# A change to a kernel

A Trainium2 kernel in Tile for eight cores. Each change is traced through the code before it is run; then its result is given, and at the end why.

## The inputs

From the reference program:

~~~python
kernel_name = 'mk_conv_preact_d1_conv_nchw768_fd60a1'
_drawn_inputs = setup_float32
def setup_float32(seed: int = 0):
    np.random.seed(seed)
    _w = jnp.asarray
    def _rec_inputs():
        import jax
        import jax.numpy as jnp
        _gk = jax.random.key(0)
        x = -0.0001538 + 1 * jax.random.normal(jax.random.fold_in(_gk, 1), (8, 768, 32, 32), jnp.float32)
        return x
    x = _rec_inputs()
    def _L0_conv_setup():
        import jax, jax.numpy as jnp
        import numpy as np
        N_HEADS = 12
        D_EMBED = 768
        D_HEAD = D_EMBED // N_HEADS
        key = jax.random.key(0)
        k1, k2, k3, k4, k5 = jax.random.split(key, 5)
        b, c, h, w = (8, D_EMBED, 32, 32)
        scale = 1.0 / np.sqrt(D_EMBED)
        return {'x': jax.random.normal(k1, (b, c, h, w), dtype=jnp.float32), 'in_proj_w': jax.random.normal(k2, (3 * D_EMBED, D_EMBED), dtype=jnp.float32) * scale, 'in_proj_b': jax.random.normal(k3, (3 * D_EMBED,), dtype=jnp.float32) * 0.02, 'out_proj_w': jax.random.normal(k4, (D_EMBED, D_EMBED), dtype=jnp.float32) * scale, 'out_proj_b': jax.random.normal(k5, (D_EMBED,), dtype=jnp.float32) * 0.02}
    _L0_conv_all = _L0_conv_setup()
    _L0_conv_in = {k: v for k, v in _L0_conv_all.items() if k in ('in_proj_w', 'in_proj_b', 'out_proj_w', 'out_proj_b', )}
    del _L0_conv_all
    return {
        "x": x,
        "L0_conv_in_proj_w": _L0_conv_in["in_proj_w"],
        "L0_conv_in_proj_b": _L0_conv_in["in_proj_b"],
        "L0_conv_out_proj_w": _L0_conv_in["out_proj_w"],
        "L0_conv_out_proj_b": _L0_conv_in["out_proj_b"],
    }
def setup_float32(seed=0):
    import zlib
    import numpy as np
    out = dict(_drawn_inputs(seed))
    spreads = {}
    factors = {'L0_conv_in_proj_b': 2.841, 'L0_conv_out_proj_b': 2.783}
    for name, (base, spread) in spreads.items():
        noise = np.random.default_rng([zlib.crc32(name.encode()), seed]).standard_normal(out[name].shape)
        drawn = base * np.exp(spread * noise) if base else spread * noise
        out[name] = jnp.asarray(drawn.astype(out[name].dtype))
    for name, factor in factors.items():
        out[name] = (out[name] * factor).astype(out[name].dtype)
    return out
def setup_inputs():
    return {k: jnp.asarray(v).astype(jnp.bfloat16) for k, v in setup_float32(0).items()}
~~~

## The kernel

This version passes the check below.

~~~python
from collections import deque
import concourse.bass as bass
from concourse import mybir
from concourse.libnrt import (
    PhysicalAddress,
    get_dma_mask_from_physical,
    logical_to_physical_core_id,
)
from concourse.masks import make_identity
F32 = mybir.dt.float32
BF16 = mybir.dt.bfloat16
AF = mybir.ActivationFunctionType
ALU = mybir.AluOpType
ET = mybir.EngineType
AX = mybir.AxisListType
NB, C, S = 8, 768, 1024
NCT = 6
NH, HD = 12, 64
NHP = 6
NKT = 8
QC = 256
NQC = S // QC
NU = 4
RING = 6
EPS = 1e-5
GC = C // 32
SAFE = 2.0**60
SQ_J = (2, 4, 5)
DVE_J = (0, 1, 3)
NWARM = (16, 2, 8)
ORDER = """k0 q00 k1 q10 k2 q20 v00 v10 v20 v30 k3 q30 k4 q40 k5 q50 v01 v11 v21 v31 q01 q11 q21 q31 q41 q51"""
WREADY = (0.0, 3.0, 10.0, 17.0)
FLIPS = {}
def input_shard_spec():
    return {}
def kernel(tc, ins, outs):
    nc = tc.nc
    x_d = ins["x"]
    w_in = ins["L0_conv_in_proj_w"]
    b_in = ins["L0_conv_in_proj_b"]
    w_out = ins["L0_conv_out_proj_w"]
    b_out = ins["L0_conv_out_proj_b"]
    out = outs[0]
    const = tc.sbuf_pool(name="const", bufs=1)
    with (
        const as const,
        tc.sbuf_pool(name="pring", bufs=RING) as pring,
        tc.sbuf_pool(name="work", bufs=2) as work,
        tc.tile_pool(name="recvd", bufs=1, space=bass.MemoryType.DRAM) as dpool,
        tc.psum_pool(name="psum", bufs=4) as psum,
    ):
        xt = const.tile([128, NCT, S], BF16, name="xt")
        xn = const.tile([128, NCT, S], BF16, name="xn")
        wt = const.tile([128, NCT, 3 * C], BF16, name="wt")
        wot = const.tile([128, NHP, NCT, 128], BF16, name="wot")
        kt = const.tile([128, NHP, S], BF16, name="kt")
        raw = const.tile([128, 14, C], BF16, name="raw")
        flag_r = const.tile([128, 7, 2 + QC], BF16, name="flag_r")
        qt = const.tile([128, NHP, S], BF16, name="qt")
        va = const.tile([128, NKT, NH, HD + 1], BF16, name="va")
        ident = const.tile([128, 128], BF16, name="ident")
        member = const.tile([32, C], BF16, name="member")
        same = const.tile([128, NCT, 3, 128], F32, name="same")
        bias_b = const.tile([24, 128], BF16, name="bias_b")
        bias = const.tile([128, 24], F32, name="bias")
        stats = const.tile([128, NCT, 2, 6], F32, name="stats")
        pst = const.tile([128, NCT, 2], F32, name="pst")
        gst = const.tile([128, NCT, 2], F32, name="gst")
        gsb = const.tile([128, NCT], F32, name="gsb")
        rstd = const.tile([128, NCT], F32, name="rstd")
        mhalf = const.tile([128, NCT], F32, name="mhalf")
        nbias = const.tile([128, NCT], F32, name="nbias")
        junk = const.tile([128, 512], BF16, name="junk")
        nc.vector.memset(junk[:], 1.0)
        nc.vector.memset(mhalf[:], -0.5)
        rall = const.tile([128, NQC * NHP, 4], F32, name="rall")
        pid = nc.scalar.partition_id()
        x_v = x_d.rearrange("b (j p) h w -> b p j (h w)", p=128)
        for j in range(NCT):
            nc.scalar.dma_start(out=xt[:, j, :], in_=x_v[bass.ds(pid, 1), :, j, :].rearrange("b p s -> (b p) s"))
        for o0 in (C, 0, 2 * C):
            for j in range(NCT):
                nc.sync.dma_start_transpose(out=wt[:, j, o0 : o0 + C], in_=w_in[o0 : o0 + C, j * 128 : (j + 1) * 128])
        for hp in range(NHP):
            nc.sync.dma_start_transpose(out=wot[:, hp, :, :].rearrange("p j o -> p (j o)"),
                                        in_=w_out[:, hp * 128 : (hp + 1) * 128])
        nc.gpsimd.dma_start(out=bias_b[0:18, :], in_=b_in.rearrange("(t p) -> t p", p=128))
        nc.gpsimd.dma_start(out=bias_b[18:24, :], in_=b_out.rearrange("(t p) -> t p", p=128))
        nc.gpsimd.memset(member[:], 1.0)
        nc.gpsimd.affine_select(out=member[:], in_=member[:], pattern=[[1, C]], compare_op=ALU.is_ge,
                                fill=0.0, base=0, channel_multiplier=-GC)
        nc.gpsimd.affine_select(out=member[:], in_=member[:], pattern=[[-1, C]], compare_op=ALU.is_ge,
                                fill=0.0, base=GC - 1, channel_multiplier=GC)
        make_identity(nc, ident[:])
        nc.gpsimd.memset(va[:, :, :, HD : HD + 1], 1.0)
        rows = (slice(0, 64), slice(64, 128))
        sync = mybir.DependencyInfo(mybir.DependencyClass.Sync, mybir.DependencyReason.DATA)
        def mm2(ks, a, lhsT, rhs, first, last):
            yield from passes(((0, ks), (1, ks)), a, lhsT, rhs, lambda p, k: p == 0 and first(k),
                              lambda p, k: p == 1 and last(k))
        def passes(seq, a, lhsT, rhs, first, last):
            fin = []
            was = None
            for p, ks in seq:
                if was is not None:
                    yield
                if was not in (None, p):
                    n = nc.tensor.nop()
                    for m in fin:
                        tc.add_manual_dep(n.ins, m.ins.name, sync, reason="row tiles swap banks")
                was = p
                for k in ks:
                    fin = []
                    for r in range(2):
                        b = r ^ p
                        fin.append(nc.tensor.matmul(a(k, b), lhsT=lhsT(k, r, b), rhs=rhs(k, r, b),
                                                    start=first(p, k), stop=last(p, k)))
        def mm6(a, n, lhsT, rhs):
            yield from mm2(range(NCT), lambda k, b: a[:, b, 0:n], lhsT, rhs, lambda k: k == 0, lambda k: k == NCT - 1)
        turns = [0]
        def turn():
            turns[0] += 1
            return {"tag": f"ps{turns[0] % 4}", "bufs": 1}
        def acc_tile():
            return psum.tile([128, 2, 512], F32, name="acc", **turn())
        def acc_tile_b():
            return psum.tile([128, 2, 1024], BF16, name="accb", **turn())
        def channel_stats(j):
            for h in range(2):
                nc.vector.bn_stats(stats[:, j, h, :], xt[:, j, h * 512 : (h + 1) * 512])
            nc.vector.bn_aggr(pst[:, j, :], stats[:, j, :, :].rearrange("p a b -> p (a b)"))
            nc.vector.scalar_tensor_tensor(pst[:, j, 1:2], pst[:, j, 0:1], pst[:, j, 0:1], pst[:, j, 1:2], ALU.mult, ALU.add)
        def group_stats(g, j):
            for i in range(max(j - 1, 0), min(j + 2, NCT)):
                nc.tensor.matmul(g[:, i, :], lhsT=same[:, j, i - j + 1, :], rhs=pst[:, j, :],
                                 start=j == 0 and i == 0, stop=j == NCT - 1 and i == NCT - 1)
        def group_scales(g):
            nc.vector.tensor_copy(gst[:], g[:])
            nc.vector.scalar_tensor_tensor(gsb[:], gst[:, :, 0], -1.0, gst[:, :, 0], ALU.mult, ALU.mult)
            nc.vector.scalar_tensor_tensor(gsb[:], gst[:, :, 1], EPS, gsb[:], ALU.add, ALU.add)
            nc.gpsimd.tensor_tensor(rstd[:], gsb[:], mhalf[:], ALU.pow)
            nc.vector.scalar_tensor_tensor(nbias[:], gst[:, :, 0], -1.0, rstd[:], ALU.mult, ALU.mult)
        def proj_k(hp):
            a = acc_tile()
            yield from mm6(a, 512,
                lambda j, r, b: wt[rows[r], j, C + hp * 128 : C + (hp + 1) * 128],
                lambda j, r, b: xn[rows[r], j, b * 512 : (b + 1) * 512])
            nc.vector.tensor_scalar(kt[:, hp, :], a[:].rearrange("p b s -> p (b s)"), bias[:, 6 + hp : 7 + hp], None, ALU.add)
        def proj_q(hp, half):
            a = acc_tile()
            s0 = half * 512
            yield from mm6(a, QC,
                lambda j, r, b: wt[rows[r], j, hp * 128 : (hp + 1) * 128],
                lambda j, r, b: xn[rows[r], j, s0 + b * QC : s0 + (b + 1) * QC])
            nc.vector.tensor_scalar(qt[:, hp, s0 : s0 + 512].rearrange("p (b s) -> p b s", b=2), a[:, :, 0:QC],
                                    bias[:, hp : hp + 1], None, ALU.add)
        def proj_v(st, half):
            a = acc_tile()
            o0 = 2 * C + half * 384
            yield from mm6(a, 384,
                lambda j, r, b: xn[rows[r], j, (st + b) * 128 : (st + b + 1) * 128],
                lambda j, r, b: wt[rows[r], j, o0 : o0 + 384])
            nc.vector.tensor_copy(va[:, st : st + 2, half * 6 : half * 6 + 6, 0:HD],
                                  a[:, :, 0:384].rearrange("p b (h d) -> p b h d", d=HD))
        ptiles = {}
        def score_unit(step, u):
            c, hp = step
            if u == 0:
                ptiles[step] = pring.tile([128, NU, 2, 2 * QC], BF16, name="pt", tag="pt")
            s = psum.tile([128, 2, 512], F32, name="sc", **turn())
            for k in range(2):
                for h in range(2):
                    nc.tensor.matmul(
                        s[:, h, k * QC : (k + 1) * QC],
                        lhsT=kt[rows[h], hp, (2 * u + k) * 128 : (2 * u + k + 1) * 128],
                        rhs=qt[rows[h], hp, c * QC : (c + 1) * QC], start=True, stop=True)
            nc.scalar.activation(ptiles[step][:, u, :, :], s[:, :, :], AF.Exp, scale=0.125)
        o_t = {}
        def av(step):
            c, hp = step
            if c not in o_t:
                o_t[c] = work.tile([128, 2, C], BF16, name="o_t", tag="o_t", bufs=NQC)
            p = ptiles.pop(step)
            a = acc_tile()
            early = NKT - 2 if step == (NQC - 1, NHP - 1) else NKT
            k1 = [(h, k) for h in range(2) for k in range(early)]
            k2 = [(h, k) for h in range(2) for k in range(early, NKT)]
            seq = ((0, k1), (1, k1), (1, k2), (0, k2)) if k2 else ((0, k1), (1, k1))
            yield from passes(seq,
                lambda i, b: a[:, b, i[0] * 65 : (i[0] + 1) * 65],
                lambda i, r, b: p[rows[r], i[1] // 2, i[0], (i[1] % 2) * QC + b * 128 : (i[1] % 2) * QC + (b + 1) * 128],
                lambda i, r, b: va[rows[r], i[1], 2 * hp + i[0], :],
                lambda q, i: q == 0 and i == (0, 0), lambda q, i: q == seq[-1][0] and i == seq[-1][1][-1])
            av4 = a[:, :, 0:130].rearrange("p q (h d) -> p q h d", d=65)
            rr = rall[:, c * NHP + hp, :].rearrange("p (q h) -> p q h", q=2)
            nc.vector.reciprocal(rr, av4[:, :, :, 64])
            if c == 0 and not coll:
                nc.vector.tensor_copy(gate[:], rall[:, c * NHP + hp, 0:1])
                open_collective(0)
            nc.vector.tensor_tensor(
                o_t[c][:, :, hp * 128 : (hp + 1) * 128].rearrange("p q (h d) -> p q h d", d=HD),
                av4[:, :, :, 0:64], rr.unsqueeze(3).to_broadcast([128, 2, 2, 64]), ALU.mult)
        ot_t = {}
        ot_last = []
        def otrans(c, hps):
            if c not in ot_t:
                ot_t[c] = work.tile([128, NHP, QC], BF16, name="ot_t", tag="ot_t")
            a = acc_tile_b()
            for k, hp in enumerate(hps):
                for q in range(2):
                    for r in range(2):
                        col = (k * 2 + q) * 64
                        nc.tensor.transpose(
                            a[:, r, col : col + 64], o_t[c][rows[r], q, hp * 128 : (hp + 1) * 128], ident[rows[r], rows[r]])
            for k, hp in enumerate(hps):
                ot_last[:] = [nc.vector.tensor_scalar(
                    ot_t[c][:, hp, :].rearrange("p (q r s) -> p r q s", q=2, r=2),
                    a[:, :, k * 128 : (k + 1) * 128].rearrange("p r (q s) -> p r q s", q=2),
                    bias[:, 12 + hp : 13 + hp], None, ALU.add)]
        y_t = {}
        def new_y(c):
            y_t[c] = work.tile([128, 2 + NCT * QC], BF16, name="y_t", tag="y_t")
        order = []
        def after(a, b):
            tc.add_manual_dep(a.ins, b.ins.name, sync, reason="order on the engine")
        def outproj(c, jp):
            if jp == 0:
                new_y(c)
            a = acc_tile()
            yield from mm6(a, QC,
                lambda hp, r, b: wot[rows[r], hp, 2 * jp + b, :],
                lambda hp, r, b: ot_t[c][rows[r], hp, :])
            emit_y(c, jp, a)
        def last_av(hold):
            c = NQC - 1
            new_y(c)
            hold[:] = [acc_tile()]
            part = outproj_part(c, hold[0], ((0, range(3)), (0, range(3, NHP - 1)), (1, range(NHP - 1))))
            g = av((c, NHP - 1))
            for k in (g, g, g, part, g):
                next(k, None)
            hold.append(part)
        def last_otrans(hps, hold):
            c = NQC - 1
            next(hold[1])
            otrans(c, hps)
            next(hold[1], None)
            make_flags(ot_last[0])
        def outproj_late(c, hold):
            yield from outproj_part(c, hold[0], ((1, (NHP - 1,)), (0, (NHP - 1,))))
            flagged = order[-1]
            emit_y(c, 0, hold[0])
            after(order[1], flagged)
        def outproj_part(c, a, seq):
            yield from passes(seq, lambda hp, b: a[:, b, 0:QC],
                lambda hp, r, b: wot[rows[r], hp, b, :],
                lambda hp, r, b: ot_t[c][rows[r], hp, :],
                lambda p, hp: p == 0 and hp == 0, lambda p, hp: p == 0 and hp == NHP - 1)
        def emit_y(c, jp, a):
            for b in range(2):
                j = 2 * jp + b
                order.append(nc.vector.scalar_tensor_tensor(
                    y_t[c][:, 2 + j * QC : 2 + (j + 1) * QC], a[:, b, 0:QC], bias[:, 18 + j : 19 + j],
                    xt[:, j, c * QC : (c + 1) * QC], ALU.add, ALU.add))
        out_v = out.rearrange("b (j p) h w -> b p j (h w)", p=128)
        recv_d = dpool.tile([128, 7, NCT * QC], BF16, name="recv_d")
        raw_r = raw[:].rearrange("p (r a) c -> p r (a c)", r=7)
        wt_r = wt[:].rearrange("p j o -> p (j o)")[:, 0 : 7 * NCT * QC].rearrange("p (r a) -> p r a", r=7)
        recvs = [recv_d[:], raw_r, raw_r, wt_r]
        flag2 = const.tile([128, 2], F32, name="flag2")
        flags = const.tile([128, 16], F32, name="flags")
        flag_i = const.tile([1, 1], mybir.dt.int32, name="flag_i")
        ones = const.tile([128, 1], F32, name="ones")
        gate = const.tile([128, 1], F32, name="gate")
        nc.gpsimd.memset(flags[:], 0.0)
        nc.gpsimd.memset(ones[:], 1.0)
        coll = []
        def open_collective(c):
            last = c == NQC - 1
            cm = tc.collective(replica_groups=[list(range(8))], shared_outs=[recvs[c]] + [flag_r[:]] * last + [gate[:]] * (c == 0),
                               sems=NCT if last else 3, alternate_barrier_sems=True)
            coll[:] = [cm, cm.__enter__()]
        def close_collective():
            coll[0].__exit__(None, None, None)
        def to_root(sem, src, dst, store):
            cc = coll[1]
            for arm in tc.SwitchCoreId([ET.Pool, ET.SP], n=256):
                rank = arm.logical % 8
                root_l = arm.logical - rank
                def phys(lg):
                    return logical_to_physical_core_id(lg, arm.node_id_4, trn_type="TRN2")
                if rank:
                    pa = PhysicalAddress.from_phys(phys(root_l), node_id=arm.node_id_4)
                    mask = get_dma_mask_from_physical(arm.pa.phys, pa.phys)
                    cc.remote_dma(dst[:, rank - 1, :], src, remote_sem=sem,
                                  pid=pa.pnc, routing_id=pa.rid, dma_engine_mask=mask)
                else:
                    n = sum(
                        bin(get_dma_mask_from_physical(phys(root_l + r), arm.pa.phys)).count("1")
                        for r in range(1, 8)
                    )
                    cc.wait_entry_barrier(synchronizes=[dst])
                    cc.wait_inc(sem, n, acquire=[dst])
                    store()
        def gather(c, si, j0, nj):
            y = y_t[c]
            first = c == NQC - 1 and j0 == 0
            dst = flag_r[:] if first else recvs[c][:, :, j0 * QC : (j0 + nj) * QC]
            src = y[:, 2 + j0 * QC - 2 * first : 2 + (j0 + nj) * QC]
            def store():
                ov = out_v[:, :, j0 : j0 + nj, c * QC : (c + 1) * QC]
                nc.sync.dma_start(out=ov[0], in_=y[:, 2 + j0 * QC : 2 + (j0 + nj) * QC].rearrange("p (j s) -> p j s", j=nj))
                for j in range(nj):
                    nc.sync.dma_start(out=ov[1:8, :, j, :].rearrange("r p s -> p r s"),
                                      in_=dst[:, :, 2 * first + j * QC : 2 * first + (j + 1) * QC])
                if first:
                    nc.gpsimd.tensor_copy(flags[:, 0:14].rearrange("p (r t) -> p r t", r=7), dst[:, :, 0:2])
                    nc.gpsimd.tensor_copy(flags[:, 14:16], y[:, 0:2])
            to_root(coll[1].sems[si], src, dst, store)
        def make_flags(behind):
            r = rall[:].rearrange("p a b -> p (a b)")
            f = y_t[NQC - 1]
            for k, (op, cmp, bound) in enumerate(((ALU.max, ALU.is_gt, SAFE), (ALU.min, ALU.is_lt, 1.0 / SAFE))):
                after(nc.vector.tensor_reduce(flag2[:, k : k + 1], r, AX.X, op), behind)
                order[:] = [nc.vector.tensor_scalar(f[:, k : k + 1], flag2[:, k : k + 1], bound, None, cmp)]
        def exact():
            for sec in range(3):
                nc.sync.dma_start(out=raw[:, 0:NCT, :], in_=w_in[sec * C : (sec + 1) * C, :].rearrange("(t p) c -> p t c", p=128))
                for t in range(NCT):
                    a = psum.tile([128, NCT, 128], BF16, name="xa", **turn())
                    for j in range(NCT):
                        nc.tensor.transpose(a[:, j, :], raw[:, t, j * 128 : (j + 1) * 128], ident[:])
                    nc.vector.tensor_copy(wt[:, :, sec * C + t * 128 : sec * C + (t + 1) * 128], a[:])
            with tc.For_i(0, NB, 1) as b:
                nc.sync.dma_start(out=xt[:], in_=x_v[bass.ds(b, 1)].rearrange("b p j s -> (b p) j s"))
                g = psum.tile([128, NCT, 2], F32, name="xg", **turn())
                for j in range(NCT):
                    channel_stats(j)
                    group_stats(g, j)
                group_scales(g)
                for j in range(NCT):
                    nc.vector.tensor_scalar(xn[:, j, :], xt[:, j, :], rstd[:, j : j + 1], nbias[:, j : j + 1], ALU.mult, ALU.add)
                for hp in range(NHP):
                    for dst, o0, bi in ((qt, 0, 0), (kt, C, 6)):
                        a = acc_tile()
                        for h in range(2):
                            for j in range(NCT):
                                nc.tensor.matmul(a[:, h, :], lhsT=wt[:, j, o0 + hp * 128 : o0 + (hp + 1) * 128],
                                                 rhs=xn[:, j, h * 512 : (h + 1) * 512], start=j == 0, stop=j == NCT - 1)
                        nc.vector.tensor_scalar(dst[:, hp, :], a[:].rearrange("p b s -> p (b s)"),
                                                bias[:, bi + hp : bi + hp + 1], None, ALU.add)
                for t in range(NKT):
                    a = acc_tile()
                    for h in range(2):
                        for j in range(NCT):
                            nc.tensor.matmul(a[:, h, 0:384], lhsT=xn[:, j, t * 128 : (t + 1) * 128],
                                             rhs=wt[:, j, 2 * C + h * 384 : 2 * C + (h + 1) * 384],
                                             start=j == 0, stop=j == NCT - 1)
                    nc.vector.tensor_copy(va[:, t, :, 0:HD].rearrange("p (a h) d -> p a h d", a=2),
                                          a[:, :, 0:384].rearrange("p a (h d) -> p a h d", d=HD))
                for c in range(NQC):
                    o = work.tile([128, 2, C], BF16, name="xo", tag="o_t", bufs=NQC)
                    for q in range(2):
                        for hd in range(NH):
                            hp, rw = hd // 2, rows[hd % 2]
                            s = acc_tile()
                            s0 = c * QC + q * 128
                            for h in range(2):
                                nc.tensor.matmul(s[:, h, :], lhsT=qt[rw, hp, s0 : s0 + 128],
                                                 rhs=kt[rw, hp, h * 512 : (h + 1) * 512], start=True, stop=True)
                            m = work.tile([128, 4], F32, name="xm", tag="xm")
                            nc.vector.tensor_reduce(m[:, 0:1], s[:].rearrange("p a b -> p (a b)"), AX.X, ALU.max)
                            nc.vector.tensor_scalar(m[:, 1:2], m[:, 0:1], -0.125, None, ALU.mult)
                            p = pring.tile([128, 2, S], BF16, name="xp", tag="pt")
                            nc.scalar.activation(p[:, 0, :], s[:].rearrange("p a b -> p (a b)"), AF.Exp,
                                                 scale=0.125, bias=m[:, 1:2], accum_out=m[:, 2:3])
                            nc.vector.reciprocal(m[:, 3:4], m[:, 2:3])
                            a = psum.tile([128, NKT, 128], BF16, name="xpt", **turn())
                            for k in range(NKT):
                                nc.tensor.transpose(a[:, k, :], p[:, 0, k * 128 : (k + 1) * 128], ident[:])
                            nc.vector.tensor_copy(p[:, 1, :], a[:].rearrange("p k q -> p (k q)"))
                            u = psum.tile([128, HD], F32, name="xu", **turn())
                            for k in range(NKT):
                                nc.tensor.matmul(u[:], lhsT=p[:, 1, k * 128 : (k + 1) * 128], rhs=va[:, k, hd, 0:HD],
                                                 start=k == 0, stop=k == NKT - 1)
                            nc.vector.tensor_scalar(o[:, q, hd * HD : (hd + 1) * HD], u[:], m[:, 3:4], None, ALU.mult)
                    ot = work.tile([128, NHP, QC], BF16, name="xot", tag="ot_t")
                    for hp in range(NHP):
                        a = psum.tile([128, QC], BF16, name="xoa", **turn())
                        for q in range(2):
                            nc.tensor.transpose(a[:, q * 128 : (q + 1) * 128], o[:, q, hp * 128 : (hp + 1) * 128], ident[:])
                        nc.vector.tensor_scalar(ot[:, hp, :], a[:], bias[:, 12 + hp : 13 + hp], None, ALU.add)
                    y = work.tile([128, NCT, QC], BF16, name="xy", tag="y_t")
                    for j in range(NCT):
                        a = psum.tile([128, QC], F32, name="xya", **turn())
                        for hp in range(NHP):
                            nc.tensor.matmul(a[:], lhsT=wot[:, hp, j, :], rhs=ot[:, hp, :],
                                             start=hp == 0, stop=hp == NHP - 1)
                        nc.vector.scalar_tensor_tensor(y[:, j, :], a[:], bias[:, 18 + j : 19 + j],
                                                       xt[:, j, c * QC : (c + 1) * QC], ALU.add, ALU.add)
                    nc.sync.dma_start(out=out_v[bass.ds(b, 1), :, :, c * QC : (c + 1) * QC].rearrange("b p j s -> (b p) j s"),
                                      in_=y[:])
        def plan():
            P = 0.263
            static = []
            ready = {}
            def add(key, deps, cost, dve, fn, *a):
                static.append((key, deps, cost, dve, lambda: fn(*a)))
            def add_k(hp):
                add(("k", hp), [("wk", 0)], 12 * P, 1.2, proj_k, hp)
            def add_q(hp, c):
                add(("q", hp, c), [("wq", 0)], 6 * P, 0.65, proj_q, hp, c)
            def add_v(st, half):
                add(("v", st, half), [("wv", 0)], 9 * P, 0.9, proj_v, st, half)
            ready.update({("wk", 0): WREADY[0], ("wq", 0): WREADY[1], ("wv", 0): WREADY[2], ("wo", 0): WREADY[3]})
            for w in ORDER.split():
                n = [int(d) for d in w if d.isdigit()]
                if w[0] == "k":
                    add_k(*n)
                elif w[0] == "q":
                    add_q(*n)
                elif w[0] == "v":
                    add_v(2 * n[0], n[1])
            steps = [(c, hp) for c in range(NQC) for hp in range(NHP)]
            units = deque()
            cand = []
            avq = []
            post = deque()
            t = 0.0
            dve_free = 0.0
            act = [0.0]
            ps = [0.0] * 4
            nps = 0
            AHEAD = 1
            av_done = 0
            decision = 0
            extra = 0
            av_left = {c: set(range(NHP)) for c in range(NQC)}
            issued_steps = 0
            ACT = 0.92
            BLOCK, BLOCK_US, QUEUE = 256, 3.65, 35
            LAT = 0.25
            def unit_at(s, u):
                c, hp = s
                if u == 0 and issued_steps - av_done >= RING:
                    return None
                r = [ready.get(("q", hp, c // 2)), ready.get(("k", hp))]
                return None if None in r else max(r + [ps[nps % 4], act[0] - AHEAD])
            def deps_at(deps, slot=True):
                r = [ready.get(d) for d in deps]
                return None if None in r else max(r + [ps[nps % 4]] * slot)
            hist = deque([(0, -4.0), (14, 0.0)], maxlen=40)
            block = -0.35
            def pe(cost, n):
                nonlocal t, block
                i0 = hist[-1][0]
                edge = -(-(i0 + 1) // BLOCK) * BLOCK
                if edge <= i0 + n:
                    frac = (edge - i0) / n
                    at = t + frac * cost
                    seq = at
                    for (a, ta), (b, tb) in zip(hist, list(hist)[1:] + [(edge, at)]):
                        if a <= edge - QUEUE <= b:
                            seq = ta + (tb - ta) * (edge - QUEUE - a) / max(b - a, 1)
                    block = max(seq, block + BLOCK_US)
                    t += max(0.0, block + 0.05 - at)
                t += cost
                hist.append((i0 + n, t))
            def size(key):
                if key in (("av", NQC - 1, NHP - 1), ("ot", NQC - 1, 2)):
                    return 140 if key[0] == "av" else 36
                return {"av": 128, "ot": 24, "wv": 24}.get(key[0] if isinstance(key, tuple) else key, 48)
            def issue_unit():
                nonlocal issued_steps, nps
                s, u = units.popleft()
                if u == 0:
                    issued_steps += 1
                score_unit(s, u)
                pe(P, 8)
                act[0] = max(act[0], t + LAT) + ACT
                ps[nps % 4] = act[0] + LAT
                nps += 1
                if u == NU - 1:
                    avq.append((act[0] + LAT, s))
            def next_unit():
                nonlocal extra
                if not units:
                    for s in steps:
                        if s[0] and ("k", NHP - 1) not in ready and extra >= 7:
                            break
                        if s[0] == NQC - 1 and steps[0][0] < s[0]:
                            break
                        r = unit_at(s, 0)
                        if r is not None and r <= max(t, ps[nps % 4], act[0] - AHEAD):
                            units.extend((s, u) for u in range(NU))
                            steps.remove(s)
                            extra += s[0] > 0
                            break
                        if r is not None:
                            cand.append(r)
                return unit_at(*units[0]) if units else None
            def start(item):
                nonlocal nps
                key, cost, dve, fn = item
                g = fn()
                if key == "late":
                    slot = hold_slot.pop()
                else:
                    slot = nps % 4
                    ps[slot] = 1e9
                    nps += 1
                if key == ("av", NQC - 1, NHP - 1):
                    hold_slot.append(slot)
                    slot = nps % 4
                    ps[slot] = 1e9
                    nps += 1
                if key == "late":
                    finish((item, slot, g))
                    return None
                if g is None:
                    pe(cost, size(key))
                    done(item, slot)
                    return None
                next(g)
                pe(cost / 2, size(key) / 2)
                return item, slot, g
            def done(item, slot):
                nonlocal dve_free
                dve_free = max(dve_free, t + LAT) + item[2]
                ps[slot] = dve_free + LAT
                key = item[0]
                if isinstance(key, tuple):
                    ready[key] = (dve_free - item[2] + 0.33 if key[0] == "ot" else dve_free) + LAT
                if isinstance(key, tuple) and key[0] == "av":
                    c, hp = key[1:]
                    av_left[c].remove(hp)
                    if c == NQC - 1:
                        post_last(hp)
                    elif not av_left[c] & set(range(hp // 3 * 3, hp // 3 * 3 + 3)):
                        post_half(c, hp // 3, not av_left[c])
            def finish(run):
                item, slot, g = run
                for _ in g:
                    pass
                pe(item[1] / 2, size(item[0]) / 2 + 1)
                done(item, slot)
            hold = []
            hold_slot = []
            def post_half(c, half, last):
                post.append(([("av", c, 3 * half + i) for i in range(3)] + [("y", c - 2, 2)] * (c > 1), ("ot", c, half), 0.3, 1.0,
                             lambda: otrans(c, range(3 * half, 3 * half + 3))))
                if last:
                    for jp in range(3):
                        def f(jp=jp):
                            yield from outproj(c, jp)
                            gather(c, jp, 2 * jp, 2)
                            if jp == 2:
                                close_collective()
                                open_collective(c + 1)
                        post.append(([("ot", c, 0), ("ot", c, 1), ("wo", 0)],
                                     ("y", c, jp), 6 * P, 0.7, f))
            def post_last(hp):
                c = NQC - 1
                for part, hps in enumerate(((0, 1, 2), (3, 4), (5,))):
                    if hp in hps and not av_left[c] & set(hps):
                        late = part == 2
                        post.append(([("y", c - 2, 2)] + [("av", c, h) for h in hps] + [("ot", c, 1)] * late,
                                     ("ot", c, part), 0.1 * len(hps) + 3.5 * P * late, 0.33 * len(hps),
                                     lambda hps=hps: last_otrans(hps, hold) if 5 in hps else otrans(c, hps)))
                if hp == NHP - 1:
                    for jp in range(3):
                        def f(jp=jp):
                            yield from outproj(c, jp) if jp else outproj_late(c, hold)
                            for i in range(2):
                                gather(c, 2 * jp + i, 2 * jp + i, 1)
                        post.append(([("ot", c, 2)], ("y", c, jp) if jp else "late", 6 * P if jp else P, 0.8, f))
            def choose(r):
                nonlocal av_done
                nonlocal decision
                found = []
                for i, it in enumerate(post):
                    r0 = deps_at(it[0], it[1] != "late")
                    if r0 is not None and r0 <= t:
                        found.append(("post", i))
                    elif r0 is not None:
                        cand.append(r0)
                    if it[1] == "late":
                        break
                hungry = r is None and act[0] - t < 2.0 and issued_steps - av_done < RING
                for kind in ("static", "av") if hungry else ("av", "static"):
                    if kind == "static":
                        for i, it in enumerate(static[:10]):
                            r = deps_at(it[1])
                            if r is not None and r <= t:
                                found.append((kind, i))
                            elif r is not None:
                                cand.append(r)
                        continue
                    for i, (at, s) in enumerate(avq):
                        final = s == (NQC - 1, NHP - 1)
                        r = deps_at([("ot", NQC - 1, 0)] if final else
                                    [("v", st, s[1] // 3) for st in range(0, NKT, 2)])
                        if r is not None:
                            r = max(r, at - 0.85 * final)
                            if r <= t:
                                found.append((kind, i))
                            else:
                                cand.append(r)
                if not found:
                    return None
                decision += 1
                pick = FLIPS.get(decision, 0)
                if pick == 9 and cand:
                    return None
                kind, i = found[pick % len(found)]
                if kind == "post":
                    it = post[i]
                    del post[i]
                    return it[1:]
                if kind == "static":
                    it = static.pop(i)
                    return (it[0],) + it[2:]
                s = avq.pop(i)[1]
                av_done += 1
                if s == (NQC - 1, NHP - 1):
                    return ("av",) + s, 1.07 + 1.5 * P, 0.45, lambda: last_av(hold)
                return ("av",) + s, 1.07, 0.45, lambda: av(s)
            def unit_now():
                r = next_unit()
                if r is not None and r <= t:
                    issue_unit()
                    return True, r
                if r is not None:
                    cand.append(r)
                return False, r
            open_runs = deque()
            while steps or units or avq or post or static or open_runs:
                cand.clear()
                did, r = unit_now()
                if did:
                    while unit_now()[0]:
                        pass
                    if open_runs:
                        finish(open_runs.popleft())
                    continue
                item = choose(r) if len(open_runs) < 2 else None
                if item is not None:
                    prev = open_runs.popleft() if open_runs else None
                    run = start(item)
                    if run is not None:
                        open_runs.append(run)
                    if prev is not None:
                        finish(prev)
                    continue
                if open_runs:
                    t += 0.25
                    finish(open_runs.popleft())
                    continue
                t = max(t + 0.01, min(cand))
            print("planned", t, act[0], dve_free)
        with tc.manual_schedule(engines={ET.PE}):
            warm = psum.tile([128, 2, 512], F32, name="warm", **turn())
            def keep_warm(n):
                for i in range(n):
                    for r in range(2):
                        nc.tensor.matmul(warm[:, r, :], lhsT=junk[rows[r], 0:128], rhs=junk[rows[r], :],
                                         start=True, stop=True)
            nc.gpsimd.memset(same[:, 0, 0, :], 0.0)
            nc.gpsimd.memset(same[:, NCT - 1, 2, :], 0.0)
            for jj in range(0, NCT, 2):
                a = acc_tile()
                for b in range(2):
                    lo, hi = max(jj + b - 1, 0), min(jj + b + 2, NCT)
                    d = lo - (jj + b - 1)
                    nc.tensor.matmul(a[:, b, d * 128 : (d + hi - lo) * 128], lhsT=member[:, (jj + b) * 128 : (jj + b + 1) * 128],
                                     rhs=member[:, lo * 128 : hi * 128], start=True, stop=True)
                    nc.vector.tensor_scalar(same[:, jj + b, d : d + hi - lo, :].rearrange("p d c -> p (d c)"),
                                            a[:, b, d * 128 : (d + hi - lo) * 128], 1.0 / GC, None, ALU.mult)
            b_ps = psum.tile([128, 24], BF16, name="b_ps", **turn())
            nc.tensor.transpose(b_ps[:], bias_b[:], ident[0:24, 0:24])
            nc.vector.tensor_copy(bias[:], b_ps[:])
            keep_warm(NWARM[0])
            for j in SQ_J:
                nc.scalar.activation(kt[:, j, :], xt[:, j, :], AF.Square, scale=(1.0 / S) ** 0.5, accum_out=pst[:, j, 1:2])
            g_ps = psum.tile([128, NCT, 2], F32, name="g_ps", **turn())
            for j in range(NCT):
                if j in DVE_J:
                    channel_stats(j)
                else:
                    nc.vector.tensor_scalar(xn[:, j, :], xt[:, j, :], 1.0 / S, None, ALU.mult, ALU.add, accum_out=pst[:, j, 0:1])
                group_stats(g_ps, j)
                keep_warm(NWARM[1 if j < NCT - 1 else 2])
            group_scales(g_ps)
            for j in range(NCT):
                if j in (2, 5):
                    nc.scalar.activation(xn[:, j, :], xt[:, j, :], AF.Identity, scale=rstd[:, j : j + 1], bias=nbias[:, j : j + 1])
                else:
                    nc.vector.tensor_scalar(xn[:, j, :], xt[:, j, :], rstd[:, j : j + 1], nbias[:, j : j + 1], ALU.mult, ALU.add)
            plan()
            close_collective()
        after(nc.vector.tensor_reduce(flag2[:, 0:1], flags[:], AX.X, ALU.max), order[-1])
        f_ps = psum.tile([1, 1], F32, name="f_ps", **turn())
        nc.tensor.matmul(f_ps[:], lhsT=flag2[:, 0:1], rhs=ones[:], start=True, stop=True)
        nc.vector.tensor_scalar(flag_i[:], f_ps[:], 0.0, None, ALU.is_gt)
        unsafe = nc.values_load(flag_i[0:1, 0:1], min_val=0, max_val=1)
        with tc.If(unsafe > 0):
            exact()
~~~

## The check

Each version is built for the chip and then run in the instruction-level simulator with its race detector on. The run must end, and the outputs must be finite and agree with the reference within bounds. A version can fail by a data race, a semaphore race, a deadlock, NaN or inf, wrong values, a read of memory that it has not written, or a refusal by the build. The simulator fills memory that was never written with NaN and refuses most reads of bytes that still belong to an earlier tile. Tile gives a tile its slot at its first write; tiles of one tag take their slots in the order in which the code first writes them, while other ready work may be reordered; a deadlock over slots is found when the kernel is built.

## Change 1, to the kernel above

~~~diff
--- before.py
+++ after.py
@@ -27,9 +27,8 @@
 SAFE = 2.0**60
 SQ_J = (2, 4, 5)
 DVE_J = (0, 1, 3)
-NWARM = (16, 2, 8)
+NWARM = (10, 3, 8)
 ORDER = """k0 q00 k1 q10 k2 q20 v00 v10 v20 v30 k3 q30 k4 q40 k5 q50 v01 v11 v21 v31 q01 q11 q21 q31 q41 q51"""
-WREADY = (0.0, 3.0, 10.0, 17.0)
 FLIPS = {}
 def input_shard_spec():
     return {}
@@ -74,10 +73,11 @@
         nc.vector.memset(junk[:], 1.0)
         nc.vector.memset(mhalf[:], -0.5)
         rall = const.tile([128, NQC * NHP, 4], F32, name="rall")
-        pid = nc.scalar.partition_id()
+        pids = nc.sync.partition_id(), nc.scalar.partition_id()
         x_v = x_d.rearrange("b (j p) h w -> b p j (h w)", p=128)
         for j in range(NCT):
-            nc.scalar.dma_start(out=xt[:, j, :], in_=x_v[bass.ds(pid, 1), :, j, :].rearrange("b p s -> (b p) s"))
+            eng, pid = (nc.sync, nc.scalar)[j % 2], pids[j % 2]
+            eng.dma_start(out=xt[:, j, :], in_=x_v[bass.ds(pid, 1), :, j, :].rearrange("b p s -> (b p) s"))
         for o0 in (C, 0, 2 * C):
             for j in range(NCT):
                 nc.sync.dma_start_transpose(out=wt[:, j, o0 : o0 + C], in_=w_in[o0 : o0 + C, j * 128 : (j + 1) * 128])
@@ -135,7 +135,7 @@
                 nc.tensor.matmul(g[:, i, :], lhsT=same[:, j, i - j + 1, :], rhs=pst[:, j, :],
                                  start=j == 0 and i == 0, stop=j == NCT - 1 and i == NCT - 1)
         def group_scales(g):
-            nc.vector.tensor_copy(gst[:], g[:])
+            nc.vector.tensor_copy(gst[:], g)
             nc.vector.scalar_tensor_tensor(gsb[:], gst[:, :, 0], -1.0, gst[:, :, 0], ALU.mult, ALU.mult)
             nc.vector.scalar_tensor_tensor(gsb[:], gst[:, :, 1], EPS, gsb[:], ALU.add, ALU.add)
             nc.gpsimd.tensor_tensor(rstd[:], gsb[:], mhalf[:], ALU.pow)
@@ -402,6 +402,7 @@
                                       in_=y[:])
         def plan():
             P = 0.263
+            WREADY = (0.0, 3.0, 10.0, 19.0)
             static = []
             ready = {}
             def add(key, deps, cost, dve, fn, *a):
@@ -665,24 +666,29 @@
                     for r in range(2):
                         nc.tensor.matmul(warm[:, r, :], lhsT=junk[rows[r], 0:128], rhs=junk[rows[r], :],
                                          start=True, stop=True)
-            nc.gpsimd.memset(same[:, 0, 0, :], 0.0)
-            nc.gpsimd.memset(same[:, NCT - 1, 2, :], 0.0)
+            keep_warm(NWARM[0])
+            zero = const.tile([32, 128], BF16, name="zero")
+            nc.vector.memset(zero[:], 0.0)
             for jj in range(0, NCT, 2):
                 a = acc_tile()
                 for b in range(2):
                     lo, hi = max(jj + b - 1, 0), min(jj + b + 2, NCT)
                     d = lo - (jj + b - 1)
+                    if hi - lo < 3:
+                        e = 0 if d else 2
+                        nc.tensor.matmul(a[:, b, e * 128 : (e + 1) * 128], lhsT=member[:, (jj + b) * 128 : (jj + b + 1) * 128],
+                                         rhs=zero[:], start=True, stop=True)
                     nc.tensor.matmul(a[:, b, d * 128 : (d + hi - lo) * 128], lhsT=member[:, (jj + b) * 128 : (jj + b + 1) * 128],
                                      rhs=member[:, lo * 128 : hi * 128], start=True, stop=True)
-                    nc.vector.tensor_scalar(same[:, jj + b, d : d + hi - lo, :].rearrange("p d c -> p (d c)"),
-                                            a[:, b, d * 128 : (d + hi - lo) * 128], 1.0 / GC, None, ALU.mult)
-            b_ps = psum.tile([128, 24], BF16, name="b_ps", **turn())
-            nc.tensor.transpose(b_ps[:], bias_b[:], ident[0:24, 0:24])
-            nc.vector.tensor_copy(bias[:], b_ps[:])
-            keep_warm(NWARM[0])
+                nc.scalar.mul(same[:, jj : jj + 2, :, :].rearrange("p b d c -> p b (d c)"), a[:, :, 0:384], 1.0 / GC)
+            turn()
+            gb = acc_tile()
+            g_ps = gb[:, 0, 0 : 2 * NCT].rearrange("p (j t) -> p j t", t=2)
+            nc.tensor.matmul(gb[:, 1, 0:24], lhsT=bias_b[:], rhs=ident[0:24, 0:24], start=True, stop=True)
+            nc.vector.tensor_copy(bias[:], gb[:, 1, 0:24])
+            keep_warm(NWARM[1])
             for j in SQ_J:
                 nc.scalar.activation(kt[:, j, :], xt[:, j, :], AF.Square, scale=(1.0 / S) ** 0.5, accum_out=pst[:, j, 1:2])
-            g_ps = psum.tile([128, NCT, 2], F32, name="g_ps", **turn())
             for j in range(NCT):
                 if j in DVE_J:
                     channel_stats(j)
~~~

### Trace

1. The diff, hunk by hunk.
 - `NWARM` becomes (10, 3, 8). The global `WREADY` is removed and redefined inside `plan()` with last entry 19.0.
 - `pids` holds partition ids for SP and ACT. The six loads into `xt` alternate between the two queues.
 - `group_scales` reads `g` instead of `g[:]`.
 - `keep_warm(NWARM[0])` moves first, and a new `zero` tile [32,128] BF16 appears. The two gpsimd memsets of `same` are replaced by matmuls with `zero`. Six DVE scalings become three `nc.scalar.mul`.
 - `b_ps` and `g_ps` become two banks of one tile `gb`, after a bare `turn()`. The bias transpose becomes a matmul against `ident`.

2. Names. `WREADY` is read only in `ready.update(... WREADY[0] ...)`, inside `plan()` and after the new assignment. `pid` is rebound in the loop; afterwards it occurs only as the keyword `pid=pa.pnc`. `NWARM` has indices 0, 1 and 2 in use. Every name resolves.

3. Does 19.0 for `wo` change the planned issue order? `("wo", 0)` gates only outproj items of chunks 0 to 2. Their other dependency `("ot", 0, 1)` needs av for hp 3 to 5, which needs `("v", st, 1)` for every st and k3 to k5. The score units for all hp need six k at 12·0.263 = 3.16, about 19. The v blocks for both halves add 8·2.37, about 19 more. The modelled time is therefore near 38 or later when the first outproj becomes eligible, so neither 17 nor 19 binds. `NWARM` does not enter the model. The plan keeps its order, and with it the order of collectives and gathers.

4. x loads. j = 0, 2, 4 go on SP with `pids[0]`, and j = 1, 3, 5 on ACT with `pids[1]`. Each queue uses the id read on its own engine, so no register is borrowed across engines. The slices `xt[:, j, :]` are disjoint 2 KiB rows, and each is read by stats, those of j = 2, 4, 5 by Square too, under Tile's dependencies. SP then issues the transposes into `wt` and `wot`, which do not overlap `xt`. The Trainium skill's DMA page lets a transpose run beside ordinary DMAs, and all transposes still come from SP alone. This closes.

5. The `same` build. Do the columns fit?
 - j = 0: lo = 0, hi = 2, d = 1. Since hi−lo = 2, e = 0. Zero goes to columns 0:128 and member to 128:384.
 - j = 2: lo = 1, hi = 4, d = 0. Columns 0:384 are written by one matmul.
 - j = 5: lo = 4, hi = 6, d = 0, e = 2. Member goes to 0:256 and zero to 256:384.
 
 All 384 columns of both banks are written before `scalar.mul` reads `a[:, :, 0:384]`. The output view is [128, 2, 384], matching the input. The second `start=True` in a bank clears bits and not data, as the Trainium skill's PSUM page states, so the zero block stays readable. The slots used by `group_stats` (i−j+1) are 1, 2 for j = 0 and 0, 1 for j = 5, so the zero blocks are not consumed in any case. The value is a count times 1/24 in fp32, as before.

6. Operand legality. `zero` and `member` both start at partition 0 with 32 partitions and are BF16; output is F32, 128 or 384 columns, within a bank. ACT may read PSUM and write F32 to SBUF; a two-bank input has the form of `s[:, :, :]` in the Exp. Both matmuls of a bank use the same row tile, so different row tiles do not meet there. `zero` is written in full by the DVE memset before its read, and Tile adds the wait.

7. The bias matmul. lhsT `bias_b[:]` is [24,128] and rhs `ident[0:24, 0:24]`, so the output is [128,24], equal to the transpose. Each product is a bf16 value times 1 with zeros added, exact in F32. Both DMAs fill rows 0:18 and 18:24, so all 24 rows are written. The copy goes to `bias` F32.

8. PSUM tags. warm is turn 1, tag ps1. The three acc tiles are turns 2, 3, 4: ps2, ps3, ps0. The bare `turn()` makes 5, and `gb` is turn 6: ps2. The plan starts at turn 7, ps3, exactly as before, since the old order was b_ps 5 and g_ps 6.
 Previously `b_ps` shared ps1 with warm and was written before it. Now warm is written first and stays live through the stats, which would have made a ps1 tile at turn 5 wait on warm; the skipped turn avoids that.
 `gb` waits for the jj = 0 acc, whose last reader is the first `scalar.mul`. That instruction needs only the first matmuls, which PE issues earlier. Turn 9 takes ps1 after the last `keep_warm`, before which PE needs nothing from turn 9. No cycle forms.

9. PE order under `manual_schedule`: keep_warm(10) needs `junk`; the member matmuls need gpsimd selects and `zero`; the bias matmul needs `ident`, `bias_b` and the slot; then keep_warm(3) and the stats. Could ACT's `scalar.mul` sit behind a Square that needs PE? Square needs only `xt`, so whichever is first, ACT advances.

10. Do the bias and statistics groups disturb each other's bits? `gb[:, 1, 0:24]` lies in the second 2 KiB bank, `g_ps = gb[:, 0, 0:12]` in the first. The single `start` at j = 0, i = 0 clears bank 0 only, and later i values overwrite first and then add: i = 2 is first met at j = 1, with its bits clear. The DVE copy of bias reads bank 1 while PE may write bank 0: different banks, no collision. Warm keeps row tile r on bank r in every call, and ps1's next tile starts with row r on bank r, whether from `passes` with p = 0, a score unit or `otrans`.

11. `group_scales(g)`. On the main path `g_ps` is an access pattern [128,6,2], matching `gst[:]`. In `exact()` `g` is the tile from `psum.tile` itself, passed whole. Whether the builder takes a tile where an access pattern stood is not decided by a printed line; the Trainium skill does not say. If taken, shape and bytes equal `g[:]`. This stays as the residual risk.

12. Space. `zero` adds 256 bytes. With 32-byte rounding:
 - const: xt, xn, kt, qt 49152; wt 27648; wot 9216; raw 21504; flag_r 3616; va 12480; ident 256; member 1536; same 9216; bias_b 256; bias 96; stats 288; pst and gst 128; four small 128; junk 1024; rall 384; flag tiles 192. Sum 137120.
 - pring 6·8192 = 49152; o_t 12288; ot_t 6144; y_t 6208; xm 64. Sum 73856.
 
 The total is 210976, plus 256 makes 211232, below about 208 KiB. PSUM stays at four tags of two banks.

13. Weighing. No race, cycle, bit clash or unwritten read was found. The riskiest new access is `g_ps` sharing `gb` with the bias; it closes on `gb[:, 1, 0:24]` being a separate bank and on the bare `turn()` keeping `gb` off warm's tag. The whole-tile operand in `exact()` is the only open point, a possible build refusal. The forecast is a pass.

Verdict before the run: it passes the check (chance of passing: 84 in 100).

### Result

The version passed the check.

## Why change 1 passed

A near version deadlocked:

~~~text
concourse.bass_interp.DeadlockException: Deadlock detected!
Tile b_ps_224 (needed by I-225, InstMatmult from kernel.py::685) is waiting for a slot of tag 'ps1' of pool 'psum' (bufs=1); all of that tag's slots are held by warm_187.
If the tiles on a line above must be live at the same time, raise bufs= for their tag or give some of them another tag.
Core 0, ins I-226, InstTensorCopy from kernel.py::686 deadlocked waiting for instruction I-225, InstMatmult from kernel.py::685 to complete in instruction I-226
Core 0, ins I-227, InstMatmult from kernel.py::667 deadlocked waiting for instruction I-225, InstMatmult from kernel.py::685 to start in instruction I-227
[cut]
~~~

From that version to this one:

~~~diff
--- before.py
+++ after.py
@@ -136,5 +136,5 @@
                                  start=j == 0 and i == 0, stop=j == NCT - 1 and i == NCT - 1)
         def group_scales(g):
-            nc.vector.tensor_copy(gst[:], g[:])
+            nc.vector.tensor_copy(gst[:], g)
             nc.vector.scalar_tensor_tensor(gsb[:], gst[:, :, 0], -1.0, gst[:, :, 0], ALU.mult, ALU.mult)
             nc.vector.scalar_tensor_tensor(gsb[:], gst[:, :, 1], EPS, gsb[:], ALU.add, ALU.add)
@@ -682,11 +682,12 @@
                                      rhs=member[:, lo * 128 : hi * 128], start=True, stop=True)
                 nc.scalar.mul(same[:, jj : jj + 2, :, :].rearrange("p b d c -> p b (d c)"), a[:, :, 0:384], 1.0 / GC)
-            b_ps = psum.tile([128, 24], BF16, name="b_ps", **turn())
-            nc.tensor.transpose(b_ps[:], bias_b[:], ident[0:24, 0:24])
-            nc.vector.tensor_copy(bias[:], b_ps[:])
+            turn()
+            gb = acc_tile()
+            g_ps = gb[:, 0, 0 : 2 * NCT].rearrange("p (j t) -> p j t", t=2)
+            nc.tensor.matmul(gb[:, 1, 0:24], lhsT=bias_b[:], rhs=ident[0:24, 0:24], start=True, stop=True)
+            nc.vector.tensor_copy(bias[:], gb[:, 1, 0:24])
             keep_warm(NWARM[1])
             for j in SQ_J:
                 nc.scalar.activation(kt[:, j, :], xt[:, j, :], AF.Square, scale=(1.0 / S) ** 0.5, accum_out=pst[:, j, 1:2])
-            g_ps = psum.tile([128, NCT, 2], F32, name="g_ps", **turn())
             for j in range(NCT):
                 if j in DVE_J:
~~~

The riskiest point is which tag the first PSUM tile after the `same` build receives. This version moves `keep_warm(NWARM[0])` ahead of that build, so `warm` (turn 1, tag ps1) is written first. It must stay live through the later `keep_warm` calls.

In the near version `b_ps` was turn 5. By `turns[0] % 4` that is also ps1, with `"bufs": 1`. The message prints the result: `b_ps_224`, needed by I-225, waits for a slot of ps1 held by `warm_187`. I-227, a matmul likely from the next `keep_warm`, waits for I-225 to start. PE keeps code order under `manual_schedule`, so `warm`'s last matmuls sit behind the very instruction that waits for `warm`'s release. I-226, the bias copy, waits for I-225 too. The deciding rules are one slot per tag (code and message) and a slot taken at first write (the check's statement).

The kernel before the change also put `warm` and `b_ps` on ps1. It was safe because `b_ps` was written and copied out before `warm`'s first write.

Here the bare `turn()` discards turn 5 and `gb` is turn 6, ps2. That slot's earlier holder, the jj = 0 accumulator, is released by the first `nc.scalar.mul`, which needs only PE work issued earlier. Bias and statistics share `gb` in separate banks, and the plan still starts at turn 7.

On a chip. No chip run of this version is shown, and a pass in the simulator leaves that open.

The trace in hindsight. The forecast was right. Step 8 decided it. It found that a ps1 tile at turn 5 would wait on `warm`, that the skipped turn avoids this, and that `gb` on ps2 waits only for the jj = 0 accumulator. The near version's message confirms the first part, naming ps1, `b_ps_224` and `warm_187`.

One step slips: step 6 gives the outputs as 128 or 384 columns, but the `member` matmuls for j = 0 and j = 5 write 256, as step 5 lists. That also fits in a bank, so nothing turns on it.

Step 11 left open whether the builder takes the whole tile in `exact()`. The pass settles that it builds. Whether that branch ran is not printed, so its values there are not shown to have been checked. Step 3's near-38 time is an estimate from the printed costs; its claim that the plan's order is unchanged is not shown separately by any run.

To carry over. When a long-lived PSUM tile's first write is moved earlier under round-robin tags with one slot each, recount the tag of every tile first written between that first write and its last use, and check that none that the same in-order engine must write before that last use shares its tag.
